# A change to a kernel

A Trainium2 kernel in raw Bass. Each change is traced through the code before it is run; then its result is given, and at the end why.

## The inputs

From the reference program:

~~~python
kernel_name = 'mk_adaln_d1_jaxref_r8_c17eb3'
~~~

The reference program's inputs, by name, type and shape:

~~~text
L0_attn_x: float32 [2, 512, 256]
L0_attn_Wq: float32 [256, 256]
L0_attn_Wk: float32 [256, 256]
L0_attn_Wv: float32 [256, 256]
L0_attn_Wo: float32 [256, 256]
L0_attn_conv_w: float32 [256, 1, 4]
L0_attn_conv_b: float32 [256]
L0_attn_Wig: float32 [256, 256]
L0_attn_big: float32 [256]
L0_attn_Wog: float32 [256, 256]
L0_attn_bog: float32 [256]
L0_attn_Wg: float32 [256, 16]
L0_attn_bg: float32 [16]
L0_attn_vnw: float32 [16]
L0_attn_vnb: float32 [16]
L0_attn_mnw: float32 [16]
L0_attn_mnb: float32 [16]
L0_attn_gnw: float32 [256]
L0_attn_gnb: float32 [256]
L0_attn_ln1w: float32 [256]
L0_attn_ln1b: float32 [256]
L0_attn_ln2w: float32 [256]
L0_attn_ln2b: float32 [256]
L0_attn_Wgate: float32 [256, 1024]
L0_attn_Wval: float32 [256, 1024]
L0_attn_Wout: float32 [1024, 256]
L0_ffn_gate_weight: float32 [16, 256]
L0_ffn_gate_up_weights: float32 [16, 352, 256]
L0_ffn_down_weights: float32 [16, 256, 176]
L0_ffn_shared_gate_up: float32 [704, 256]
L0_ffn_shared_down: float32 [256, 352]
L0_c: float32 [2, 256]
L0_wmod: float32 [256, 1536]
~~~

## The kernel

This version passes the check below. Parts that the changes do not touch are left out, as marked.

~~~python
import concourse.bass as bass
from concourse import mybir
from contextlib import ExitStack
FP32 = mybir.dt.float32
FP32R = mybir.dt.float32r
ALU = mybir.AluOpType
ACT = mybir.ActivationFunctionType
AX = mybir.AxisListType
P = 128
NB = 2
T = 512
C = 256
KC = C // P
NT = T // P
NH, HD = 16, 16
KCONV = 4
PAD = KCONV - 1
FF = 1024
NF = FF // P
NE, FE = 16, 176
NG = NE + 1
HIDDEN = NE * FE + 2 * FE
NM = -(-HIDDEN // P)
WM = 2 * KC * P + C
TOPK = 4
EPS = 1e-5
LN_HALF = -0.6931471805599453
COLS = ["ln1w", "ln1b", "cw0", "cw1", "cw2", "cw3", "cb", "big", "bg", "bog", "gnw", "gnb", "ln2w", "ln2b"]
ONCE = ["vnw", "vnb", "mnw", "mnb"]
NPAR = 2 * len(COLS) + len(ONCE)
MATS = ["q", "k", "ig", "v", "ga", "og", "o"]
LOG_SET, SILU_SET = "natural_log_exp_and_others", "silu_and_others"
LEAD = 8
NQ = NM + LEAD
SLOTS = 4
NCH_FF, NCH_OUT = 4, 2
NR = NE * FE // P
GATES = 3
ORDER = [NR, NR + 1, *range(6), NR + 2, *range(6, NR)]
def tile_of(q):
    return ORDER[q % NM]
def step_of(b, i):
    return i + LEAD * b
def gated_tile(b, i):
    return tile_of(step_of(b, i)) < NR
def gate_number(b, i):
    return sum(gated_tile(b, j) for j in range(i))
def gate_pieces(t):
    edges = sorted({t * P, (t + 1) * P, *(e * FE for e in range(NE + 1) if t * P < e * FE < (t + 1) * P)})
    return [(a // FE, a - t * P, b - t * P) for a, b in zip(edges, edges[1:])]
TENSOR_PLAN = """
    shift.0 shift.1 modulation.0 modulation.1 t1.0 q.0 t1.1 k.0 q.1 k.1 v.0 ig.0 ga.0 ssk.0 og.0 v.1 ssv.0 ig.1
    ga.1 u.0 ssk.1 mem.0 og.1 oc.0 vo.0 ssv.1 wo.0 tw.0 u.1 mem.1 oc.1 t2.0 vo.1 up.0.0 wo.1 up.0.1 tw.1
    down.0.0 up.0.2 down.0.1 up.0.3 down.0.2 up.0.4 down.0.3 t2.1 up.0.5 down.0.4 up.0.6 down.0.5 up.0.7
    down.0.6 down.0.7 up.1.0 tm.0 up.1.1 down.1.0 up.1.2 down.1.1 up.1.3 down.1.2 up.1.4 t3.0 down.1.3 up.1.5
    logits.0 down.1.4 up.1.6 down.1.5 up.1.7 wt.0 down.1.6 down.1.7 tm.1 eup.0.0 eup.0.1 edown.0.0 eup.0.2
    edown.0.1 eup.0.3 edown.0.2 t3.1 eup.0.4 edown.0.3 eup.0.5 logits.1 edown.0.4 eup.0.6 edown.0.5 wt.1 eup.0.7
    edown.0.6
"""
SCALAR_PLAN = """
    shift.0 shift.1 wsm.0 wsm.1 gate.0 wsm.2 chunk.0 chunk.1 gate.1 h1.0 q.0 h1.1 wsm.3 wsm.4 wsm.5 wsm.6 k.0
    xconv.0 v.0 q.1 k.1 ig.0 ga.0 xconv.1 og.0 rk.0 v.1 rv.0 ig.1 ga.1 sqm.0 rm.0 og.1 sqo.0 ro.0 rk.1 gated.0
    rv.1 wo.0 chunk.2 sqm.1 rm.1 chunk.3 sqo.1 chunk.4 h2.0 ro.1 gated.1 silu.0.0 chunk.5 wo.1 hid.0.0 silu.0.1
    hid.0.1 silu.0.2 hid.0.2 silu.0.3 hid.0.3 silu.0.4 hid.0.4 silu.0.5 hid.0.5 h2.1 silu.0.6 hid.0.6 silu.0.7
    hid.0.7 acc.0 silu.1.0 hid.1.0 silu.1.1 hid.1.1 silu.1.2 hid.1.2 silu.1.3 hid.1.3 silu.1.4 hid.1.4 h3.0
    silu.1.5 hid.1.5 exp.0 ehigh.0.0 silu.1.6 hid.1.6 silu.1.7 ehigh.0.1 hid.1.7 acc.1 ehigh.0.2 esilu.0.0
    ehid.0.0 ehigh.0.3 esilu.0.1 ehid.0.1 ehigh.0.4 esilu.0.2 ehid.0.2 ehigh.0.5 esilu.0.3 ehid.0.3 ehigh.0.6
    esilu.0.4 h3.1 ehid.0.4 ehigh.0.7 esilu.0.5 exp.1 ehid.0.5 ehigh.0.8 esilu.0.6 ehid.0.6 ehigh.0.9 esilu.0.7
    ehid.0.7
"""
VECTOR_PLAN = """
    var0.0 var0.1 scaled0.0 shifted.0 var1.0 scaled0.1 shifted.1 var1.1 hn1.0 vsum scaled modc hn1.1 h1lo.0
    modg.0 modg.1 h1lo.1 conv.0.0 conv.0.1 xlo.0 conv.1.0 conv.1.1 a1.0 xlo.1 gamma.0 uk.0 uv.0 mem.0 a1.1
    gamma.1 o1.0 osig.0 gated.0 uk.1 outlo.0 uv.1 wo.0 mem.1 var2.0 o1.1 osig.1 hn2.0 h2lo.0 gated.1 outlo.1
    prod.0.0 hidlo.0.0 prod.0.1 wo.1 var2.1 hidlo.0.1 prod.0.2 hidlo.0.2 prod.0.3 hidlo.0.3 hn2.1 prod.0.4
    hidlo.0.4 prod.0.5 hidlo.0.5 prod.0.6 hidlo.0.6 prod.0.7 hidlo.0.7 h2lo.1 prod.1.0 hidlo.1.0 sum3.0 gated3.0
    prod.1.1 plus_x.0 hidlo.1.1 var3.0 prod.1.2 hidlo.1.2 prod.1.3 hn3.0 hidlo.1.3 prod.1.4 hidlo.1.4 h3lo.0
    prod.1.5 lgsub.0 hidlo.1.5 topk.0 prod.1.6 hidlo.1.6 prod.1.7 hidlo.1.7 wt.0 sum3.1 gated3.1 egated.0.0
    plus_x.1 elo.0.0 var3.1 egated.0.1 elo.0.1 egated.0.2 elo.0.2 hn3.1 egated.0.3 elo.0.3 egated.0.4 h3lo.1
    elo.0.4 egated.0.5 lgsub.1 topk.1 elo.0.5 egated.0.6 elo.0.6 egated.0.7 elo.0.7 wt.1
"""
POOL_PLAN = """
    rstd.0.0 rstd.1.0 wsm.0 rstd.0.1 rstd.1.1 wsm.1 vcentre wsm.2 wsm.3 wsm.4 sqk.0 wsm.5 sqv.0 wsm.6 sqk.1
    chunk.0 chunk.1 sqq.0 sqq.1 sqv.1 chunk.2 rstd.0.2 chunk.3 chunk.4 chunk.5 rstd.1.2 rstd.0.3 elow.0 elow.1 elow.2 elow.3 rstd.1.3 elow.4 elow.5 elow.6 elow.7
"""
def plan(text):
    for step in text.split():
        name, *args = step.split(".")
        yield name, [int(a) for a in args]
def adaln_block_kernel(nc, x, cT, wmod, par, wsm, wff, wout, wgate, wmoe, sel, mats, out):
    ctx = ExitStack()
    with ctx:
        def sb(name, shape, dt=FP32):
            return ctx.enter_context(nc.sbuf_tensor(name, shape, dt))
        def sem(name):
            return ctx.enter_context(nc.semaphore(name))
        mats_sb = sb("mats_sb", [P, 3, P])
        ident, blk, cen = (mats_sb[:, i, :] for i in range(3))
        blk_eps = sb("blk_eps", [P, P])
        par_sb = sb("par_sb", [P, NPAR])
        half = sb("half", [P, NPAR])
        wg_sb = sb("wg_sb", [P, KC, NE])
        cT_sb = sb("cT_sb", [P, KC * NB])
        cs = sb("cs", [P, KC * NB])
        cB = sb("cB", [P, KC * NB, P])
        const = sb("const", [P, 6])
        mod = sb("mod", [P, NB, 4, C])
        modc = sb("modc", [P, 2 * KC, NB])
        gtmp = sb("gtmp", [P, 2, C])
        wsm_hi = sb("wsm_hi", [P, KC, len(MATS) * C], FP32R)
        wsm_lo = sb("wsm_lo", [P, KC, len(MATS) * C], FP32R)
        wff_hi = sb("wff_hi", [P, KC, 2 * FF], FP32R)
        wff_lo = sb("wff_lo", [P, KC, 2 * FF], FP32R)
        wout_hi = sb("wout_hi", [P, NF, C], FP32R)
        wout_lo = sb("wout_lo", [P, NF, C], FP32R)
        stage = sb("stage", [P, 2, 1024])
        wT = sb("wT", [NE, NB, T])
        w_rows = nc.dram_tensor("w_rows", (NB, NE, T), FP32)
        vmean = sb("vmean", [P, KC * NH])
        hm = [sb(f"hm{b}", [P, NT, C]) for b in range(NB)]
        hpad = [sb(f"hpad{b}", [P, KC, PAD + T]) for b in range(NB)]
        W = [[sb(f"w{b}_{i}", [P, KC, T]) for i in range(7)] for b in range(NB)]
        a_hi = [sb(f"a_hi{b}", [P, KC, T], FP32R) for b in range(NB)]
        a_lo = [sb(f"a_lo{b}", [P, KC, T], FP32R) for b in range(NB)]
        b_hi = [sb(f"b_hi{b}", [P, KC, T], FP32R) for b in range(NB)]
        b_lo = [sb(f"b_lo{b}", [P, KC, T], FP32R) for b in range(NB)]
        st = [sb(f"st{b}", [P, NT, 6]) for b in range(NB)]
        mv = [sb(f"mv{b}", [P, NT, 2]) for b in range(NB)]
        rr = [sb(f"rr{b}", [P, NT]) for b in range(NB)]
        top8 = [sb(f"top8{b}", [P, NT, 8]) for b in range(NB)]
        sc = [sb(f"sc{b}", [P, NT, NE + 4]) for b in range(NB)]
        rep = [sb(f"rep{b}", [P, NT, NE + 4]) for b in range(NB)]
        sums = [sb(f"sums{b}", [P, NT]) for b in range(NB)]
        wres = [sb(f"wres{b}", [P, NT, NE]) for b in range(NB)]
        gate_b = [sb(f"gate_b{b}", [P, GATES, T]) for b in range(NB)]
        PS = [ctx.enter_context(nc.psum_tensor(f"ps{i}", [P, 2, T], FP32)) for i in range(4)]
        PA = lambda b: PS[2 * b]
        PB = lambda b: PS[2 * b + 1]
        tok = lambda ps: ps[:, :, :].rearrange("p a (t c) -> p (a t) c", c=C)
        wmod_raw = [W[0][2 + i] for i in range(3)]
        wsm_raw = [W[1][3 + i] for i in range(4)]
        v_raw = wsm_raw[MATS.index("v") // 2][:, :, MATS.index("v") % 2 * C:(MATS.index("v") % 2 + 1) * C]
        def col(name, c=0, of=None):
            j = 2 * COLS.index(name) + c if name in COLS else 2 * len(COLS) + ONCE.index(name)
            return (par_sb if of is None else of)[:, j:j + 1]
        def mat(w, name, k, m):
            o = MATS.index(name) * C + m * P
            return w[:, k, o:o + P]
        f32 = lambda ap: ap.bitcast(FP32)
        S = {}
        def s(name):
            return S[name]
        for name in (
            "cT_in par_in mats_in wg_in x_again out_done "
            "cs_ready cB_ready const_ready par_half blk_eps_ready "
            "mod_shift mod_shift_sb mod_gate mod_gate_sb mod_chan modc_ready modg_ready "
            "wsm_hi_ready vsum_ready vcentred wsm_ready chunk_hi chunk_split "
            "var0 rstd0 var1 rstd1 hn_ready t1_psum h1_full h1_lo "
            "q_psum q_used sqq_ready sqk_ready sqv_ready k_psum k_used v_psum v_used conv_ready x_hi x_lo "
            "ig_psum ig_tanh ga_psum ga_tanh og_psum og_tanh a1_done gamma_ready "
            "ssk_psum rk_ready ssv_psum rv_ready u_ready uc_psum mem_ready "
            "sqm_ready ssm_psum rm_ready o1_ready oc_psum sqo_ready vo_psum ro_ready "
            "gated out_hi out_lo wo_psum wo_sb tw_psum tw_used var2 rstd2 hn2_ready t2_psum h2_full h2_lo "
            "g_psum v2_psum silu_done prod_done hid_hi hid_lo down_done acc_sb tm_psum tm_used "
            "var3 rstd3 hn3_ready t3_psum h3_full h3_lo lg_psum lg_sub exp_done wres_ready wt_psum wt_ready "
            "dve_order act_order pool_order moe_hi moe_ready msum_sb mt_psum y_ready"
# ... lines 167 to 178 left out
        CH = [("ff", i) for i in range(NCH_FF)] + [("out", i) for i in range(NCH_OUT)]
# ... lines 180 to 187 left out
        def raw_slot(j):
            return W[1][4 + j][:, :, :].rearrange("p a n -> p (a n)")[:, 0:WM]
        flat = {id(w): w[:, :, :].rearrange("p k n -> p (k n)") for w in (wsm_hi, wsm_lo)}
        def mw(w, j, o=0, n=WM):
            return flat[id(w)][:, j * WM + o:j * WM + o + n]
        def mgu(w, j, k, which):
            return mw(w, j, (2 * k + which) * P, P)
        def mdn(w, j, m):
            return mw(w, j, 2 * KC * P + m * P, P)
        block = ctx.enter_context(nc.Block())
        @block.sync
        def _(sp):
            def load_wsm(i):
                n = min(2 * C, len(MATS) * C - i * 2 * C)
                sp.dma_start(wsm_raw[i][:, :, 0:n], wsm[:, :, i * 2 * C:i * 2 * C + n]).then_inc(wsm_in[i], 16)
            def load_x(b, ready):
                sp.dma_start(tok(W[b][0]), x[b * T:(b + 1) * T, :].rearrange("(t p) c -> p t c", p=P)).then_inc(ready, 16)
            def load_wmod(i):
                sp.dma_start(wmod_raw[i][:, :, :], wmod[:, :, i * T:(i + 1) * T]).then_inc(wmod_in[i], 16)
# ... lines 207 to 211 left out
            load_x(1, x_in[1])
            load_wmod(1)
            load_wmod(2)
            load_wsm(0)
            load_wsm(1)
            load_wsm(2)
            load_wsm(3)
            sp.dma_start(wg_sb[:, :, :], wgate).then_inc(s("wg_in"), 16)
            for n, (kind, i) in enumerate(CH):
                if n >= 2:
                    sp.wait_ge(s("chunk_split"), n - 1)
                src = {"ff": lambda: wff[:, :, i * 512:(i + 1) * 512], "out": lambda: wout[:, 4 * i:4 * i + 4, :]}[kind]()
                sp.dma_start(chunk(n)[0], src).then_inc(stage_in[n % 2], 16)
            for b in range(NB):
                sp.wait_ge(s("gated"), KC * (b + 1))
                if b:
                    sp.wait_ge(s("x_again"), 16)
                load_x(b, s("x_again"))
            sp.wait_ge(s("vo_psum"), KC * NB)
            sp.wait_ge(s("o1_ready"), KC * NB)
            def load_gate(b, i):
                if not 0 <= i < NM or not gated_tile(b, i):
                    return
                n = gate_number(b, i)
                if n == 0:
                    sp.wait_ge(s("wt_ready"), b + 1)
                    sp.dma_start(w_rows[b, :, :], wT[:, b, :]).then_inc(w_rows_in[b], 16)
                    sp.wait_ge(w_rows_in[b], 16)
                if n >= GATES:
                    sp.wait_ge(s(f"mprod{b}"), n - GATES + 1)
                for e, lo, hi in gate_pieces(tile_of(step_of(b, i))):
                    sp.dma_start(gate_b[b][lo:hi, n % GATES, :],
                                 w_rows[b, e:e + 1, :].broadcast_to([hi - lo, T])).then_inc(gate_in[b][n % GATES], 16)
            for q in range(NQ):
                if q >= 2:
                    sp.wait_ge(s("moe_ready"), q - 1)
                sp.dma_start(raw_slot(q % 2), wmoe[tile_of(q), :, :]).then_inc(raw_in[q % 2], 16)
                load_gate(0, q - 1)
                load_gate(1, q - 1 - LEAD)
            load_gate(1, NM - 1)
            for b in range(NB):
                sp.wait_ge(s("y_ready"), b + 1)
                sp.dma_start(out[b * T:(b + 1) * T, :].rearrange("(t p) c -> p t c", p=P),
                             hm[b][:, :, :]).then_inc(s("out_done"), 16)
            sp.wait_ge(s("out_done"), 16 * NB)
        @block.gpsimd
        def _(pool):
            n = [0]
            def link(ins):
                ins.then_inc(s("pool_order"), 1)
                n[0] += 1
                pool.wait_ge(s("pool_order"), n[0])
            def low(lo, raw, hi):
                return nc.gpsimd.tensor_tensor(lo, raw, f32(hi), ALU.subtract)
            for i, v in enumerate((EPS, 1e-12, EPS * 1e-12, LN_HALF, 1.0, -0.5)):
                nc.gpsimd.memset(const[:, i:i + 1], v)
            for b in range(NB):
                for i in range(4):
                    nc.gpsimd.memset(sc[b][:, :, NE + i:NE + i + 1], -5.0 - i)
                last = nc.gpsimd.memset(hpad[b][:, :, 0:PAD], 0.0)
            last.then_inc(s("const_ready"), 1)
            def wsm_low(m):
                raw = wsm_raw[m // 2][:, :, (m % 2) * C:(m % 2 + 1) * C]
                pool.wait_ge(s("wsm_hi_ready"), m + 1)
                low(wsm_lo[:, :, m * C:(m + 1) * C], raw, wsm_hi[:, :, m * C:(m + 1) * C]).then_inc(s("wsm_ready"), 1)
            def centre_v():
                pool.wait_ge(s("vsum_ready"), 1)
                g = v_raw.rearrange("p k (h d) -> p k h d", d=HD)
                vm = vmean[:, :].rearrange("p (k h) -> p k h", k=KC)
                for k in range(KC):
                    last = nc.gpsimd.tensor_tensor(g[:, k], g[:, k],
                                                   vm[:, k].unsqueeze(2).broadcast_to([P, NH, HD]), ALU.subtract)
                last.then_inc(s("vcentred"), 1)
            def square(b, dst, src, given, ready):
                if b == 0:
                    pool.wait_ge(s("mod_chan"), 1)
                    pool.wait_ge(s("mod_gate"), NB)
                else:
                    pool.wait_ge(s("wsm_ready"), len(MATS))
                for c in range(KC):
                    pool.wait_ge(s(given), KC * b + c + 1)
                    nc.gpsimd.tensor_tensor(W[b][dst][:, c, :], W[b][src][:, c, :], W[b][src][:, c, :],
                                            ALU.mult).then_inc(s(ready), 1)
            def chunk_low(c):
                raw, hi, lo = chunk(c)
                pool.wait_ge(s("chunk_hi"), c + 1)
                low(lo, raw, hi).then_inc(s("chunk_split"), 1)
            def rstd(b, i):
                pool.wait_ge(s(f"var{i}"), b + 1)
                link(nc.gpsimd.tensor_scalar(rr[b][:, :], mv[b][:, :, 1], EPS, None, ALU.add))
                nc.gpsimd.tensor_tensor(rr[b][:, :], rr[b][:, :], const[:, 5:6].broadcast_to([P, NT]),
                                        ALU.pow).then_inc(s(f"rstd{i}"), 1)
            def moe_low(q):
                pool.wait_ge(s("moe_hi"), q + 1)
                low(mw(wsm_lo, q % SLOTS), raw_slot(q % 2), mw(wsm_hi, q % SLOTS)).then_inc(s("moe_ready"), 1)
            steps = {
                "sqq": lambda b: square(b, 4, 1, "q_used", "sqq_ready"),
                "sqk": lambda b: square(b, 5, 2, "k_used", "sqk_ready"),
                "sqv": lambda b: square(b, 6, 3, "v_used", "sqv_ready"),
                "wsm": wsm_low, "vcentre": centre_v, "chunk": chunk_low, "rstd": rstd, "elow": moe_low,
            }
            for name, args in plan(POOL_PLAN):
                steps[name](*args)
            for q in range(LEAD, NQ):
                moe_low(q)
        @block.scalar
        def _(act):
            n = [0]
            loaded = [None]
            def link(ins):
                ins.then_inc(s("act_order"), 1)
                n[0] += 1
                act.wait_ge(s("act_order"), n[0])
            def table(name):
                if loaded[0] != name:
                    nc.scalar.preload_act_table_set(name)
                    loaded[0] = name
            eps, tiny, epstiny, lnhalf, one = (const[:, i:i + 1] for i in range(5))
            def rsqrt(out, in_, bias, scale=1.0, bias2=0.0):
                table(LOG_SET)
                link(nc.scalar.activation(out, in_, ACT.Ln, bias=bias, scale=scale))
                return nc.scalar.activation(out, out, ACT.Exp, scale=-0.5, bias=bias2)
            table(SILU_SET)
            act.wait_ge(s("cT_in"), 16)
            nc.scalar.activation(cs[:, :], cT_sb[:, :], ACT.Silu).then_inc(s("cs_ready"), 1)
            act.wait_ge(s("const_ready"), 1)
            def to_high_and_full(b, hi, full, ps, scale, bias, ready):
                for c in range(KC):
                    nc.scalar.activation(full(c), ps[:, c, :], ACT.Identity, scale=scale(c), bias=bias(c))
                    nc.scalar.activation(hi[:, c, :], ps[:, c, :], ACT.Identity, scale=scale(c),
                                         bias=bias(c)).then_inc(s(ready), 1)
            def wsm_high(m):
# ... lines 344 to 347 left out
                nc.scalar.activation(wsm_hi[:, :, m * C:(m + 1) * C],
                                     wsm_raw[m // 2][:, :, (m % 2) * C:(m % 2 + 1) * C],
                                     ACT.Copy).then_inc(s("wsm_hi_ready"), 1)
            def shift(b):
                act.wait_ge(s("mod_shift"), b + 1)
                nc.scalar.activation(mod[:, b, 1, :], PA(b)[:, 0, C:2 * C], ACT.Identity, bias=one)
                nc.scalar.activation(mod[:, b, 0, :], PA(b)[:, 0, 0:C], ACT.Copy).then_inc(s("mod_shift_sb"), 1)
            def h1(b):
                act.wait_ge(s("par_in"), 16)
                act.wait_ge(s("t1_psum"), b + 1)
                to_high_and_full(b, a_hi[b], lambda c: hpad[b][:, c, PAD:PAD + T], PB(b),
                                 lambda c: col("ln1w", c), lambda c: col("ln1b", c), "h1_full")
            def gate(b):
                act.wait_ge(s("mod_gate"), b + 1)
                nc.scalar.activation(mod[:, b, 2:4, :], PA(b)[:, 1, :].rearrange("p (j c) -> p j c", c=C),
                                     ACT.Copy).then_inc(s("mod_gate_sb"), 1)
            def q(b):
                for m in range(KC):
                    act.wait_ge(s("q_psum"), KC * b + m + 1)
                    nc.scalar.activation(W[b][1][:, m, :], PA(b)[:, m, :], ACT.Copy).then_inc(s("q_used"), 1)
            def k(b):
                if b == 0:
                    act.wait_ge(s("mod_gate"), NB)
                for m in range(KC):
                    act.wait_ge(s("k_psum"), KC * b + m + 1)
                    nc.scalar.activation(W[b][2][:, m, :], PB(b)[:, m, :], ACT.Copy).then_inc(s("k_used"), 1)
            def xconv(b):
                table(SILU_SET)
                for c in range(KC):
                    act.wait_ge(s("conv_ready"), KC * b + c + 1)
                    link(nc.scalar.activation(W[b][0][:, c, :], W[b][0][:, c, :], ACT.Silu))
                    nc.scalar.activation(b_hi[b][:, c, :], W[b][0][:, c, :], ACT.Copy).then_inc(s("x_hi"), 1)
# ... lines 380 to 387 left out
            def tanh_half(b, dst, ps, bias, given, ready):
                table(SILU_SET)
                for c in range(KC):
                    act.wait_ge(s(given), KC * b + c + 1)
                    nc.scalar.activation(dst[:, c, :], ps[:, c, :], ACT.Tanh, scale=0.5,
                                         bias=col(bias, c, of=half)).then_inc(s(ready), 1)
            def ig(b):
                act.wait_ge(s("par_half"), 1)
                act.wait_ge(s("x_lo"), KC * (b + 1))
                tanh_half(b, W[b][0], PB(b), "big", "ig_psum", "ig_tanh")
            def ga(b):
                tanh_half(b, hpad[b][:, :, 0:T], PA(b), "bg", "ga_psum", "ga_tanh")
            def og(b):
                act.wait_ge(s("a1_done"), KC * (b + 1))
                tanh_half(b, W[b][0], PA(b), "bog", "og_psum", "og_tanh")
            def rk(b):
                table(LOG_SET)
                for c in range(KC):
                    act.wait_ge(s("ssk_psum"), KC * b + c + 1)
                    rsqrt(W[b][5][:, c, :], PB(b)[:, c, :], tiny, scale=float(HD),
                          bias2=lnhalf).then_inc(s("rk_ready"), 1)
            def rv(b):
                table(LOG_SET)
                for c in range(KC):
                    act.wait_ge(s("ssv_psum"), KC * b + c + 1)
                    rsqrt(W[b][6][:, c, :], PA(b)[:, c, :], eps).then_inc(s("rv_ready"), 1)
            def sqm(b):
                for c in range(KC):
                    act.wait_ge(s("mem_ready"), KC * b + c + 1)
                    nc.scalar.activation(W[b][5][:, c, :], W[b][3][:, c, :], ACT.Square).then_inc(s("sqm_ready"), 1)
            def rm(b):
                table(LOG_SET)
                for c in range(KC):
                    act.wait_ge(s("ssm_psum"), KC * b + c + 1)
                    rsqrt(W[b][5][:, c, :], PA(b)[:, c, :], eps).then_inc(s("rm_ready"), 1)
            def sqo(b):
                for c in range(KC):
                    act.wait_ge(s("oc_psum"), KC * b + c + 1)
                    nc.scalar.activation(W[b][6][:, c, :], PB(b)[:, c, :], ACT.Square).then_inc(s("sqo_ready"), 1)
            def ro(b):
                table(LOG_SET)
                for c in range(KC):
                    act.wait_ge(s("vo_psum"), KC * b + c + 1)
                    rsqrt(W[b][6][:, c, :], PA(b)[:, c, :], epstiny).then_inc(s("ro_ready"), 1)
            def gated(b):
                for c in range(KC):
                    act.wait_ge(s("gated"), KC * b + c + 1)
                    nc.scalar.activation(a_hi[b][:, c, :], W[b][2][:, c, :], ACT.Copy).then_inc(s("out_hi"), 1)
            def wo(b):
                for c in range(KC):
                    act.wait_ge(s("wo_psum"), KC * b + c + 1)
                    nc.scalar.activation(W[b][3][:, c, :], PA(b)[:, c, :], ACT.Copy).then_inc(s("wo_sb"), 1)
            def h2(b):
                act.wait_ge(s("t2_psum"), b + 1)
                to_high_and_full(b, b_hi[b], lambda c: W[b][3][:, c, :], PA(b),
                                 lambda c: col("ln2w", c), lambda c: col("ln2b", c), "h2_full")
            def silu(b, f):
                i = b * NF + f
                table(SILU_SET)
                act.wait_ge(s("g_psum"), i + 1)
                nc.scalar.activation(W[b][1][:, f % 2, :], PA(b)[:, 0, :], ACT.Silu).then_inc(s("silu_done"), 1)
# ... lines 449 to 454 left out
            def acc(b):
                act.wait_ge(s("h2_lo"), KC * (b + 1))
                act.wait_ge(s("down_done"), (b + 1) * NF)
                for c in range(KC):
                    nc.scalar.activation(W[b][3][:, c, :], PB(b)[:, c, :], ACT.Copy).then_inc(s("acc_sb"), 1)
            def h3(b):
                act.wait_ge(s("modc_ready"), 1)
                act.wait_ge(s("t3_psum"), b + 1)
                to_high_and_full(b, b_hi[b], lambda c: W[b][3][:, c, :], PB(b),
                                 lambda c: modc[:, KC + c, b:b + 1], lambda c: modc[:, c, b:b + 1], "h3_full")
            def exp(b):
                table(LOG_SET)
                act.wait_ge(s("lg_sub"), b + 1)
                nc.scalar.activation(rep[b][:, :, 0:NE], rep[b][:, :, 0:NE], ACT.Exp).then_inc(s("exp_done"), 1)
            def chunk_high(c):
                act.wait_ge(stage_in[c % 2], 16 * (c // 2 + 1))
                raw, hi, _ = chunk(c)
                nc.scalar.activation(hi, raw, ACT.Copy).then_inc(s("chunk_hi"), 1)
# ... lines 473 to 481 left out
            def moe_silu(b, i):
                table(SILU_SET)
                act.wait_ge(s(f"mg_psum{b}"), i + 1)
                nc.scalar.activation(W[b][1][:, i % 2, :], PS[2 * b + 1][:, 0, :], ACT.Silu).then_inc(s(f"msilu{b}"), 1)
            def moe_hid(b, i):
                act.wait_ge(s(f"mgated{b}"), i + 1)
                if i >= 2:
                    act.wait_ge(s(f"mdown{b}"), i - 1)
                nc.scalar.activation(a_hi[b][:, i % 2, :], W[b][3][:, i % 2, :], ACT.Copy).then_inc(s(f"mhi{b}"), 1)
            def moe(b, i):
                moe_silu(b, i)
                moe_hid(b, i)
            steps = {
                "wsm": wsm_high, "chunk": chunk_high, "shift": shift, "h1": h1, "gate": gate, "q": q, "k": k,
                "xconv": xconv, "v": v, "ig": ig, "ga": ga, "og": og, "rk": rk, "rv": rv, "sqm": sqm, "rm": rm,
                "sqo": sqo, "ro": ro, "gated": gated, "wo": wo, "h2": h2, "silu": silu, "hid": hid, "acc": acc,
                "h3": h3, "exp": exp, "ehigh": lambda b, q: moe_high(q), "esilu": moe_silu, "ehid": moe_hid,
# ... lines 499 to 501 left out
            def sum_out(b):
                act.wait_ge(s(f"mdown{b}"), NM)
                for c in range(KC):
                    nc.scalar.activation(W[b][0][:, c, :], PS[2 * b][:, c, :], ACT.Copy).then_inc(s("msum_sb"), 1)
# ... lines 506 to 515 left out
        def _(dve):
            n = [0]
            def done(ins):
                ins.then_inc(s("dve_order"), 1)
                n[0] += 1
                return n[0]
            def link(ins):
                dve.wait_ge(s("dve_order"), done(ins))
# ... lines 524 to 530 left out
            def normalise(b, dst, rows):
                for t in range(NT):
                    last = nc.vector.tensor_scalar(dst[:, t, :], rows[:, t, :], mv[b][:, t, 0:1], rr[b][:, t:t + 1],
                                                   ALU.subtract, ALU.mult)
                return last
            def per_token(b, i):
                return mod[:, b, i, :].unsqueeze(1).broadcast_to([P, NT, C])
            dve.wait_ge(s("const_ready"), 1)
            dve.wait_ge(s("cs_ready"), 1)
            nc.vector.tensor_copy(cB[:, :, :], cs[:, :].unsqueeze(2).broadcast_to([P, KC * NB, P])).then_inc(s("cB_ready"), 1)
            def minus_high(lo, full, hi, c, given, b, ready):
                dve.wait_ge(s(given), KC * b + c + 1)
                nc.vector.tensor_tensor(lo[:, c, :], full, f32(hi[:, c, :]), ALU.subtract).then_inc(s(ready), 1)
            def var0(b):
                dve.wait_ge(x_in[b], 16)
                stats(b, tok(W[b][0]), "var0")
# ... lines 547 to 561 left out
            def var1(b):
                dve.wait_ge(s("dve_order"), at["shifted", b])
                stats(b, hm[b], "var1")
            def hn1(b):
                dve.wait_ge(s("rstd1"), b + 1)
                normalise(b, tok(W[b][1]), hm[b]).then_inc(s("hn_ready"), 1)
            def vsum():
                dve.wait_ge(wsm_in[MATS.index("v") // 2], 16)
                vw = v_raw.rearrange("p k (h d) -> p k h d", d=HD)
                link(nc.vector.tensor_reduce(vmean[:, :].rearrange("p (k h) -> p k h", k=KC), vw, AX.X, ALU.add))
                nc.vector.tensor_scalar(vmean[:, :], vmean[:, :], 1.0 / HD, None, ALU.mult).then_inc(s("vsum_ready"), 1)
            def scaled():
                dve.wait_ge(s("par_in"), 16)
                nc.vector.tensor_scalar(half[:, :], par_sb[:, :], 0.5, None, ALU.mult).then_inc(s("par_half"), 1)
                dve.wait_ge(s("mats_in"), 16)
                nc.vector.tensor_scalar(blk_eps[:, :], blk, EPS * HD, None, ALU.mult).then_inc(s("blk_eps_ready"), 1)
# ... lines 578 to 583 left out
            def h1lo(b):
                for c in range(KC):
                    minus_high(a_lo[b], hpad[b][:, c, PAD:PAD + T], a_hi[b], c, "h1_full", b, "h1_lo")
# ... lines 587 to 597 left out
            def xlo(b):
                for c in range(KC):
                    minus_high(b_lo[b], W[b][0][:, c, :], b_hi[b], c, "x_hi", b, "x_lo")
# ... lines 601 to 606 left out
            def gamma(b):
                dve.wait_ge(s("ga_tanh"), KC * (b + 1))
                nc.vector.tensor_scalar(hpad[b][:, :, 0:T], hpad[b][:, :, 0:T], 0.5, 0.5,
                                        ALU.mult, ALU.add).then_inc(s("gamma_ready"), 1)
            def modg(b):
# ... lines 612 to 614 left out
                g = mod[:, b, 2:4, :]
                link(nc.vector.tensor_scalar(gtmp[:, :, :], g, 0.0, 2.0, ALU.is_ge, ALU.mult))
                link(nc.vector.tensor_scalar(gtmp[:, :, :], gtmp[:, :, :], -1.0, None, ALU.add))
                link(nc.vector.tensor_tensor(g, g, gtmp[:, :, :], ALU.mult))
                nc.vector.scalar_tensor_tensor(g, g, 0.25, gtmp[:, :, :], ALU.max, ALU.mult).then_inc(s("modg_ready"), 1)
            def uk(b):
                for c in range(KC):
                    dve.wait_ge(s("a1_done"), KC * b + c + 1)
                    dve.wait_ge(s("rk_ready"), KC * b + c + 1)
                    done(nc.vector.tensor_tensor(W[b][2][:, c, :], W[b][2][:, c, :], W[b][5][:, c, :], ALU.mult))
# ... lines 625 to 633 left out
            def mem(b):
                dve.wait_ge(s("gamma_ready"), b + 1)
                for c in range(KC):
                    dve.wait_ge(s("uc_psum"), KC * b + c + 1)
                    nc.vector.tensor_tensor_scan(W[b][3][:, c, :], hpad[b][:, c, 0:T], PB(b)[:, c, :], 0.0,
                                                 ALU.mult, ALU.add).then_inc(s("mem_ready"), 1)
            def o1(b):
# ... lines 641 to 648 left out
            def osig(b):
                dve.wait_ge(s("og_tanh"), KC * (b + 1))
                done(nc.vector.tensor_scalar(W[b][0][:, :, :], W[b][0][:, :, :], 0.5, 0.5, ALU.mult, ALU.add))
            def gated(b):
                at = [0] * KC
                for c in range(KC):
                    dve.wait_ge(s("ro_ready"), KC * b + c + 1)
                    at[c] = done(nc.vector.scalar_tensor_tensor(W[b][2][:, c, :], PB(b)[:, c, :], col("gnw", c),
                                                                W[b][6][:, c, :], ALU.mult, ALU.mult))
                    dve.wait_ge(s("dve_order"), at[c])
                    nc.vector.scalar_tensor_tensor(W[b][2][:, c, :], W[b][2][:, c, :], col("gnb", c),
                                                   W[b][0][:, c, :], ALU.add, ALU.mult).then_inc(s("gated"), 1)
            def outlo(b):
                for c in range(KC):
                    minus_high(a_lo[b], W[b][2][:, c, :], a_hi[b], c, "out_hi", b, "out_lo")
            def wo(b):
                dve.wait_ge(s("tw_psum"), b + 1)
                nc.vector.tensor_tensor(hm[b][:, :, :], hm[b][:, :, :], tok(PB(b)), ALU.add).then_inc(s("tw_used"), 1)
            def var2(b):
                dve.wait_ge(s("tw_used"), b + 1)
                stats(b, hm[b], "var2")
            def hn2(b):
                dve.wait_ge(s("rstd2"), b + 1)
                normalise(b, tok(W[b][1]), hm[b]).then_inc(s("hn2_ready"), 1)
            def h2lo(b):
                for c in range(KC):
                    minus_high(b_lo[b], W[b][3][:, c, :], b_hi[b], c, "h2_full", b, "h2_lo")
# ... lines 676 to 681 left out
            def hidlo(b, f):
                i = b * NF + f
                dve.wait_ge(s("hid_hi"), i + 1)
                nc.vector.tensor_tensor(a_lo[b][:, f % 2, :], W[b][2][:, f % 2, :], f32(a_hi[b][:, f % 2, :]),
                                        ALU.subtract).then_inc(s("hid_lo"), 1)
            def sum3(b):
                dve.wait_ge(s("tm_psum"), b + 1)
                nc.vector.tensor_tensor(hm[b][:, :, :], hm[b][:, :, :], tok(PA(b)), ALU.add).then_inc(s("tm_used"), 1)
            def gated3(b):
                dve.wait_ge(s("tm_used"), b + 1)
                dve.wait_ge(s("modg_ready"), b + 1)
                at["gated3", b] = done(nc.vector.tensor_tensor(hm[b][:, :, :], hm[b][:, :, :], per_token(b, 2),
                                                               ALU.mult))
            def plus_x(b):
                dve.wait_ge(s("x_again"), 16 * (b + 1))
                dve.wait_ge(s("dve_order"), at["gated3", b])
                at["x", b] = done(nc.vector.tensor_tensor(hm[b][:, :, :], hm[b][:, :, :], tok(W[b][0]), ALU.add))
            def var3(b):
                dve.wait_ge(s("dve_order"), at["x", b])
                stats(b, hm[b], "var3")
            def hn3(b):
                dve.wait_ge(s("rstd3"), b + 1)
                normalise(b, tok(W[b][1]), hm[b]).then_inc(s("hn3_ready"), 1)
            def h3lo(b):
                for c in range(KC):
                    minus_high(b_lo[b], W[b][3][:, c, :], b_hi[b], c, "h3_full", b, "h3_lo")
# ... lines 708 to 730 left out
            def weights_out(b):
                dve.wait_ge(s("wt_psum"), b + 1)
                nc.vector.tensor_copy(wT[:, b, :], PB(b)[0:NE, 0, :]).then_inc(s("wt_ready"), 1)
            def moe_gated(b, i):
                j, up_bank = i % 2, PS[2 * b + 1][:, 1, :]
# ... lines 736 to 748 left out
            def moe_lo(b, i):
                j = i % 2
                dve.wait_ge(s(f"mhi{b}"), i + 1)
                nc.vector.tensor_tensor(a_lo[b][:, j, :], W[b][3][:, j, :], f32(a_hi[b][:, j, :]),
                                        ALU.subtract).then_inc(s(f"mlo{b}"), 1)
            def moe(b, i):
                moe_gated(b, i)
                moe_lo(b, i)
# ... lines 757 to 765 left out
            def finish(b):
                dve.wait_ge(s("mt_psum"), b + 1)
                link(nc.vector.tensor_tensor(tok(W[b][2]), tok(PS[2 * b + 1]), per_token(b, 3), ALU.mult))
                nc.vector.tensor_tensor(hm[b][:, :, :], hm[b][:, :, :], tok(W[b][2]), ALU.add).then_inc(s("y_ready"), 1)
            for q in range(LEAD, NQ):
                if q < NM:
                    moe(0, q)
                moe(1, q - LEAD)
                if q == NM + 1:
                    finish(0)
            finish(1)
        @block.tensor
        def _(pe):
            mm = nc.tensor.matmul
            def product(out, w_hi, w_lo, r_hi, r_lo, hi_in, lo_in, ready, start=True, stop=True, by_k=False):
                kk = range(len(r_hi))
                def high(m, k):
                    mm(out(m), w_hi(k, m), r_hi[k], start=start and k == 0, stop=False)
                    mm(out(m), w_lo(k, m), r_hi[k], start=False, stop=False)
                if by_k:
                    for k in kk:
                        hi_in(k)
                        for m in range(KC):
                            high(m, k)
                for m in range(KC):
                    if not by_k:
                        for k in kk:
                            if m == 0:
                                hi_in(k)
                            high(m, k)
                    for k in kk:
                        if m == 0:
                            lo_in(k)
                        last = mm(out(m), w_hi(k, m), r_lo[k], start=False, stop=stop and k == kk[-1])
                    if ready:
                        last.then_inc(s(ready), 1)
                return last
            def small(name, b, out, hi, lo, hi_ready, lo_ready, ready, by_k=False):
                pe.wait_ge(s("wsm_ready"), MATS.index(name) + 1)
                product(lambda m: out[:, m, :], lambda k, m: mat(wsm_hi, name, k, m),
                        lambda k, m: mat(wsm_lo, name, k, m),
                        [hi[:, k, :] for k in range(KC)], [lo[:, k, :] for k in range(KC)],
                        lambda k: pe.wait_ge(s(hi_ready), KC * b + k + 1),
                        lambda k: pe.wait_ge(s(lo_ready), KC * b + k + 1), ready, by_k=by_k)
            def to_channels(out, rows):
                for c in range(KC):
                    for t in range(NT):
                        last = nc.tensor.transpose(out[:, c, t * P:(t + 1) * P], rows[:, t, c * P:(c + 1) * P], ident)
                return last
            def to_tokens(out, chans, given):
                for c in range(KC):
                    given(c)
                    for t in range(NT):
                        last = nc.tensor.transpose(out[:, t, c * P:(c + 1) * P], chans[:, c, t * P:(t + 1) * P], ident)
                return last
            cB4 = cB[:, :, :].rearrange("p (k b) m -> p k b m", b=NB)
            def shift(b):
                pe.wait_ge(s("cB_ready"), 1)
                pe.wait_ge(wmod_in[0], 16)
                for k in range(KC):
                    last = mm(PA(b)[:, 0, :], cB4[:, k, b, :], wmod_raw[0][:, k, :], start=k == 0, stop=k == KC - 1)
                last.then_inc(s("mod_shift"), 1)
            def t1(b):
                pe.wait_ge(s("mats_in"), 16)
                pe.wait_ge(s("hn_ready"), b + 1)
                to_channels(PB(b), tok(W[b][1])).then_inc(s("t1_psum"), 1)
            def modulation(b):
                pe.wait_ge(wmod_in[1], 16)
                pe.wait_ge(wmod_in[2], 16)
                if b == 0:
                    pe.wait_ge(s("mod_shift_sb"), 1)
                    for j in range(2 * KC):
                        part = wmod_raw[1][:, :, C + j * P:C + (j + 1) * P] if j < KC else \
                            wmod_raw[2][:, :, (j - KC) * P:(j - KC + 1) * P]
                        for k in range(KC):
                            last = mm(PA(0)[:, 0, j * NB:(j + 1) * NB], part[:, k, :], cs[:, k * NB:(k + 1) * NB],
                                      start=k == 0, stop=k == KC - 1)
                    last.then_inc(s("mod_chan"), 1)
                for g, part in enumerate((wmod_raw[1][:, :, 0:C], wmod_raw[2][:, :, C:2 * C])):
                    for k in range(KC):
                        last = mm(PA(b)[:, 1, g * C:(g + 1) * C], cB4[:, k, b, :], part[:, k, :],
                                  start=k == 0, stop=k == KC - 1)
                last.then_inc(s("mod_gate"), 1)
            def q(b):
                pe.wait_ge(s("mod_gate_sb"), b + 1)
                pe.wait_ge(s("modc_ready"), 1)
                small("q", b, PA(b), a_hi[b], a_lo[b], "h1_full", "h1_lo", "q_psum", by_k=True)
            def k(b):
                small("k", b, PB(b), a_hi[b], a_lo[b], "h1_full", "h1_lo", "k_psum")
            def v(b):
                pe.wait_ge(s("q_used"), KC * (b + 1))
                small("v", b, PA(b), a_hi[b], a_lo[b], "h1_full", "h1_lo", "v_psum")
            def ig(b):
                pe.wait_ge(s("k_used"), KC * (b + 1))
                small("ig", b, PB(b), b_hi[b], b_lo[b], "x_hi", "x_lo", "ig_psum", by_k=True)
            def ga(b):
                pe.wait_ge(s("v_used"), KC * (b + 1))
                small("ga", b, PA(b), b_hi[b], b_lo[b], "x_hi", "x_lo", "ga_psum")
            def ssk(b):
                for c in range(KC):
                    pe.wait_ge(s("ig_tanh"), KC * b + c + 1)
                    pe.wait_ge(s("sqk_ready"), KC * b + c + 1)
                    mm(PB(b)[:, c, :], blk, W[b][5][:, c, :], start=True, stop=True).then_inc(s("ssk_psum"), 1)
            def og(b):
                pe.wait_ge(s("ga_tanh"), KC * (b + 1))
                small("og", b, PA(b), b_hi[b], b_lo[b], "x_hi", "x_lo", "og_psum")
            def ssv(b):
                for c in range(KC):
                    pe.wait_ge(s("og_tanh"), KC * b + c + 1)
                    pe.wait_ge(s("sqv_ready"), KC * b + c + 1)
                    mm(PA(b)[:, c, :], blk, W[b][6][:, c, :], start=True, stop=True).then_inc(s("ssv_psum"), 1)
            def u(b):
                for c in range(KC):
                    pe.wait_ge(s("rk_ready"), KC * b + c + 1)
                    pe.wait_ge(s("u_ready"), KC * b + c + 1)
                    mm(PB(b)[:, c, :], cen, W[b][3][:, c, :], start=True, stop=True).then_inc(s("uc_psum"), 1)
            def mem(b):
                for c in range(KC):
                    pe.wait_ge(s("rv_ready"), KC * b + c + 1)
                    pe.wait_ge(s("sqm_ready"), KC * b + c + 1)
                    mm(PA(b)[:, c, :], blk, W[b][5][:, c, :], start=True, stop=True).then_inc(s("ssm_psum"), 1)
            def oc(b):
                for c in range(KC):
                    pe.wait_ge(s("mem_ready"), KC * b + c + 1)
                    pe.wait_ge(s("o1_ready"), KC * b + c + 1)
                    mm(PB(b)[:, c, :], cen, W[b][3][:, c, :], start=True, stop=True).then_inc(s("oc_psum"), 1)
            def vo(b):
                pe.wait_ge(s("blk_eps_ready"), 1)
                for c in range(KC):
                    pe.wait_ge(s("sqq_ready"), KC * b + c + 1)
                    pe.wait_ge(s("rm_ready"), KC * b + c + 1)
                    mm(PA(b)[:, c, :], blk_eps[:, :], W[b][4][:, c, :], start=True, stop=False)
                    pe.wait_ge(s("sqo_ready"), KC * b + c + 1)
                    mm(PA(b)[:, c, :], blk, W[b][6][:, c, :], start=False, stop=True).then_inc(s("vo_psum"), 1)
            def wo(b):
                pe.wait_ge(s("ro_ready"), KC * (b + 1))
                small("o", b, PA(b), a_hi[b], a_lo[b], "out_hi", "out_lo", "wo_psum", by_k=True)
            def tw(b):
                pe.wait_ge(s("gated"), KC * (b + 1))
                to_tokens(tok(PB(b)), W[b][3],
                          lambda c: pe.wait_ge(s("wo_sb"), KC * b + c + 1)).then_inc(s("tw_psum"), 1)
            def t2(b):
                pe.wait_ge(s("hn2_ready"), b + 1)
                to_channels(PA(b), tok(W[b][1])).then_inc(s("t2_psum"), 1)
            def ff_down(b, f):
                i = b * NF + f
                pe.wait_ge(s("chunk_split"), NCH_FF + 1 + f // 4)
                product(lambda m: PB(b)[:, m, :], lambda k, m: wout_hi[:, f, m * P:(m + 1) * P],
                        lambda k, m: wout_lo[:, f, m * P:(m + 1) * P],
                        [a_hi[b][:, f % 2, :]], [a_lo[b][:, f % 2, :]],
                        lambda k: pe.wait_ge(s("hid_hi"), i + 1), lambda k: pe.wait_ge(s("hid_lo"), i + 1),
                        None, start=f == 0, stop=f == NF - 1, by_k=True).then_inc(s("down_done"), 1)
            def half_ff(b, f, which, ready):
                o = (2 * f + which) * P
                out = PA(b)[:, which, :]
                for k in range(KC):
                    mm(out, wff_hi[:, k, o:o + P], b_hi[b][:, k, :], start=k == 0, stop=False)
                    mm(out, wff_lo[:, k, o:o + P], b_hi[b][:, k, :], start=False, stop=False)
                if f == 0 and which == 0:
                    pe.wait_ge(s("h2_lo"), KC * (b + 1))
                for k in range(KC):
                    last = mm(out, wff_hi[:, k, o:o + P], b_lo[b][:, k, :], start=False, stop=k == KC - 1)
                last.then_inc(s(ready), 1)
            def ff_up(b, f):
# ... lines 930 to 935 left out
                    pe.wait_ge(s("silu_done"), i)
                half_ff(b, f, 0, "g_psum")
                if f:
                    pe.wait_ge(s("prod_done"), i)
                half_ff(b, f, 1, "v2_psum")
            def tm(b):
                to_tokens(tok(PA(b)), W[b][3],
                          lambda c: pe.wait_ge(s("acc_sb"), KC * b + c + 1)).then_inc(s("tm_psum"), 1)
            def t3(b):
                pe.wait_ge(s("hn3_ready"), b + 1)
                to_channels(PB(b), tok(W[b][1])).then_inc(s("t3_psum"), 1)
            def logits(b):
                pe.wait_ge(s("wg_in"), 16)
                pe.wait_ge(s("h3_full"), KC * (b + 1))
                pe.wait_ge(s("tm_used"), b + 1)
                for t in range(NT):
                    for k in range(KC):
                        last = mm(tok(PA(b))[:, t, 0:NE], W[b][3][:, k, t * P:(t + 1) * P], wg_sb[:, k, :],
                                  start=k == 0, stop=k == KC - 1)
                last.then_inc(s("lg_psum"), 1)
            def weights_out(b):
                pe.wait_ge(s("wres_ready"), b + 1)
                for t in range(NT):
                    last = nc.tensor.transpose(PB(b)[0:NE, 0, t * P:(t + 1) * P], wres[b][:, t, :], ident)
                last.then_inc(s("wt_psum"), 1)
            def moe_half(b, slot, which):
                bank = PS[2 * b + 1][:, which, :]
                for k in range(KC):
                    mm(bank, mgu(wsm_hi, slot, k, which), b_hi[b][:, k, :], start=k == 0, stop=False)
                    mm(bank, mgu(wsm_lo, slot, k, which), b_hi[b][:, k, :], start=False, stop=False)
                    last = mm(bank, mgu(wsm_hi, slot, k, which), b_lo[b][:, k, :], start=False, stop=k == KC - 1)
                return last
            def moe_up(b, i):
                q = step_of(b, i)
                if i == 0:
                    pe.wait_ge(s("h3_lo"), KC * (b + 1))
                    pe.wait_ge(s("wt_ready"), b + 1)
                    pe.wait_ge(s("chunk_split"), len(CH))
                pe.wait_ge(s("moe_ready"), q + 1)
                if i:
                    pe.wait_ge(s(f"msilu{b}"), i)
                moe_half(b, q % SLOTS, 0).then_inc(s(f"mg_psum{b}"), 1)
                if i:
                    pe.wait_ge(s(f"mgated{b}"), i)
                moe_half(b, q % SLOTS, 1).then_inc(s(f"mu_psum{b}"), 1)
            def moe_down(b, i):
                slot, j = step_of(b, i) % SLOTS, i % 2
                pe.wait_ge(s(f"mhi{b}"), i + 1)
                for m in range(KC):
                    mm(PS[2 * b][:, m, :], mdn(wsm_hi, slot, m), a_hi[b][:, j, :], start=i == 0, stop=False)
                    mm(PS[2 * b][:, m, :], mdn(wsm_lo, slot, m), a_hi[b][:, j, :], start=False, stop=False)
                pe.wait_ge(s(f"mlo{b}"), i + 1)
                for m in range(KC):
                    last = mm(PS[2 * b][:, m, :], mdn(wsm_hi, slot, m), a_lo[b][:, j, :], start=False, stop=i == NM - 1)
                last.then_inc(s(f"mdown{b}"), 1)
            steps = {
                "shift": shift, "t1": t1, "modulation": modulation, "q": q, "k": k, "v": v, "ig": ig, "ga": ga,
                "ssk": ssk, "og": og, "ssv": ssv, "u": u, "mem": mem, "oc": oc, "vo": vo, "wo": wo, "tw": tw, "t2": t2,
                "up": ff_up, "down": ff_down, "tm": tm, "t3": t3, "logits": logits, "wt": weights_out,
                "eup": moe_up, "edown": moe_down,
            }
            for name, args in plan(TENSOR_PLAN):
                steps[name](*args)
            moe_up(0, LEAD)
            moe_down(0, LEAD - 1)
            moe_up(1, 0)
            for q in range(LEAD + 1, NM):
                moe_down(0, q - 1)
                moe_up(0, q)
                moe_down(1, q - 1 - LEAD)
                moe_up(1, q - LEAD)
            moe_down(0, NM - 1)
            for q in range(NM, NQ):
                moe_up(1, q - LEAD)
                moe_down(1, q - 1 - LEAD)
                if q == NM + 1:
                    to_tokens(tok(PS[1]), W[0][0], lambda c: pe.wait_ge(s("msum_sb"), c + 1)).then_inc(s("mt_psum"), 1)
            moe_down(1, NM - 1)
            to_tokens(tok(PS[3]), W[1][0], lambda c: pe.wait_ge(s("msum_sb"), KC + c + 1)).then_inc(s("mt_psum"), 1)
def kernel(**inputs):
    import numpy as np
    import concourse.bacc as bacc
    from concourse.bass_utils import run_bass_kernel_spmd
    a = {k.replace("L0_", ""): np.asarray(v) for k, v in inputs.items()}
    f = np.float32
    def rows(w):
        return np.ascontiguousarray(w.reshape(-1, P, w.shape[1]).transpose(1, 0, 2))
    per_channel = {
        "ln1w": a["attn_ln1w"], "ln1b": a["attn_ln1b"], "cb": a["attn_conv_b"], "big": a["attn_big"],
        "bg": np.repeat(a["attn_bg"], HD), "bog": a["attn_bog"], "gnw": a["attn_gnw"], "gnb": a["attn_gnb"],
        "ln2w": a["attn_ln2w"], "ln2b": a["attn_ln2b"],
        **{f"cw{k}": a["attn_conv_w"][:, 0, k] for k in range(KCONV)},
    }
    par = np.concatenate([per_channel[n].reshape(KC, P).T for n in COLS]
                         + [np.tile(a["attn_" + n], P // HD)[:, None] for n in ONCE], axis=1)
    wsm = rows(np.concatenate([a["attn_Wq"], a["attn_Wk"], a["attn_Wig"], a["attn_Wv"],
                               np.repeat(a["attn_Wg"], HD, axis=1), a["attn_Wog"], a["attn_Wo"]], axis=1))
    gv = np.stack([a["attn_Wgate"].reshape(C, NF, P), a["attn_Wval"].reshape(C, NF, P)], axis=2)
    wff = rows(gv.reshape(C, 2 * FF))
    wout = rows(a["attn_Wout"])
    gu, sg = a["ffn_gate_up_weights"], a["ffn_shared_gate_up"]
    fill = NM * P - HIDDEN
    gate = np.concatenate([gu[:, :FE].reshape(-1, C), sg[:2 * FE], np.zeros((fill, C), f)])
    up = np.concatenate([gu[:, FE:].reshape(-1, C), sg[2 * FE:], np.zeros((fill, C), f)])
    down = np.concatenate([a["ffn_down_weights"].transpose(0, 2, 1).reshape(-1, C), a["ffn_shared_down"].T,
                           np.zeros((fill, C), f)])
    g = np.stack([gate, up]).reshape(2, NM, P, KC, P).transpose(1, 4, 3, 0, 2).reshape(NM, P, 2 * KC * P)
    wmoe = np.concatenate([g, down.reshape(NM, P, C)], axis=2)
    unit = np.minimum(np.arange(NM * P) // FE, NE)
    sel = np.tile((unit[None, :] == np.arange(NG)[:, None]).astype(f), (3, 1))
    head = np.arange(P) // HD
    block_mean = ((head[:, None] == head[None, :]) / HD).astype(f)
    mats = np.stack([np.eye(P, dtype=f), block_mean, np.eye(P, dtype=f) - block_mean], axis=1)
# ... lines 1049 to 1056 left out
    args = [nc.dram_tensor(k, v.shape, FP32, kind="ExternalInput").ap() for k, v in arrays.items()]
    args.append(nc.dram_tensor("out", (NB * T, C), FP32, kind="ExternalOutput").ap())
# ... lines 1059 to 1062 left out
~~~

## The check

Each version is built for the chip and then run in the instruction-level simulator with its race detector on. The run must end, and the outputs must be finite and agree with the reference within bounds. A version can fail by a data race, a semaphore race, a deadlock, NaN or inf, wrong values, a read of memory that it has not written, or a refusal by the build. The simulator fills memory that was never written with NaN and refuses most reads of bytes that still belong to an earlier tile.

## Change 1, to the kernel above

~~~diff
--- before.py
+++ after.py
@@ -49,7 +49,7 @@
     edges = sorted({t * P, (t + 1) * P, *(e * FE for e in range(NE + 1) if t * P < e * FE < (t + 1) * P)})
     return [(a // FE, a - t * P, b - t * P) for a, b in zip(edges, edges[1:])]
 TENSOR_PLAN = """
-    shift.0 shift.1 modulation.0 modulation.1 t1.0 q.0 t1.1 k.0 q.1 k.1 v.0 ig.0 ga.0 ssk.0 og.0 v.1 ssv.0 ig.1
+    warm.3 shift.0 shift.1 modulation.0 modulation.1 warm.5 t1.0 q.0 t1.1 k.0 q.1 k.1 v.0 ig.0 ga.0 ssk.0 og.0 v.1 ssv.0 ig.1
     ga.1 u.0 ssk.1 mem.0 og.1 oc.0 vo.0 ssv.1 wo.0 tw.0 u.1 mem.1 oc.1 t2.0 vo.1 up.0.0 wo.1 up.0.1 tw.1
     down.0.0 up.0.2 down.0.1 up.0.3 down.0.2 up.0.4 down.0.3 t2.1 up.0.5 down.0.4 up.0.6 down.0.5 up.0.7
     down.0.6 down.0.7 up.1.0 tm.0 up.1.1 down.1.0 up.1.2 down.1.1 up.1.3 down.1.2 up.1.4 t3.0 down.1.3 up.1.5
@@ -107,6 +107,7 @@
         mod = sb("mod", [P, NB, 4, C])
         modc = sb("modc", [P, 2 * KC, NB])
         gtmp = sb("gtmp", [P, 2, C])
+        zero = gtmp[:, :, :].rearrange("p a c -> p (a c)")
         wsm_hi = sb("wsm_hi", [P, KC, len(MATS) * C], FP32R)
         wsm_lo = sb("wsm_lo", [P, KC, len(MATS) * C], FP32R)
         wff_hi = sb("wff_hi", [P, KC, 2 * FF], FP32R)
@@ -265,6 +266,7 @@
                 return nc.gpsimd.tensor_tensor(lo, raw, f32(hi), ALU.subtract)
             for i, v in enumerate((EPS, 1e-12, EPS * 1e-12, LN_HALF, 1.0, -0.5)):
                 nc.gpsimd.memset(const[:, i:i + 1], v)
+            nc.gpsimd.memset(gtmp[:, :, :], 0.0)
             for b in range(NB):
                 for i in range(4):
                     nc.gpsimd.memset(sc[b][:, :, NE + i:NE + i + 1], -5.0 - i)
@@ -819,6 +821,10 @@
                         last = nc.tensor.transpose(out[:, t, c * P:(c + 1) * P], chans[:, c, t * P:(t + 1) * P], ident)
                 return last
             cB4 = cB[:, :, :].rearrange("p (k b) m -> p k b m", b=NB)
+            def warm(n):
+                pe.wait_ge(s("const_ready"), 1)
+                for i in range(n):
+                    mm(PB(1)[:, 0, :], zero[:, 0:P], zero[:, :], start=True, stop=True)
             def shift(b):
                 pe.wait_ge(s("cB_ready"), 1)
                 pe.wait_ge(wmod_in[0], 16)
@@ -989,7 +995,7 @@
                     last = mm(PS[2 * b][:, m, :], mdn(wsm_hi, slot, m), a_lo[b][:, j, :], start=False, stop=i == NM - 1)
                 last.then_inc(s(f"mdown{b}"), 1)
             steps = {
-                "shift": shift, "t1": t1, "modulation": modulation, "q": q, "k": k, "v": v, "ig": ig, "ga": ga,
+                "warm": warm, "shift": shift, "t1": t1, "modulation": modulation, "q": q, "k": k, "v": v, "ig": ig, "ga": ga,
                 "ssk": ssk, "og": og, "ssv": ssv, "u": u, "mem": mem, "oc": oc, "vo": vo, "wo": wo, "tw": tw, "t2": t2,
                 "up": ff_up, "down": ff_down, "tm": tm, "t3": t3, "logits": logits, "wt": weights_out,
                 "eup": moe_up, "edown": moe_down,
~~~

### Trace

1. Hunks in order.
   - TENSOR_PLAN: `warm.3` goes before `shift.0`, and `warm.5` goes between `modulation.1` and `t1.0`.
   - `zero` is a [128, 512] view of `gtmp` [P, 2, C], FP32. No bytes are added.
   - Pool: a memset of `gtmp` is added between the `const` memsets and the `sc`/`hpad` memsets.
   - PE: `warm(n)` waits on `const_ready` >= 1, then issues n matmuls into `PB(1)[:, 0, :]`, that is PS[3], first bank.
   - The `steps` table gains the key `warm`.

2. Names and parsing. `plan` splits `warm.3` into name `warm` and args [3], so `warm(3)` runs its loop for i = 0, 1, 2, and `warm(5)` for i = 0..4. `warm` is defined before `steps`. `zero` is set in the outer body right after `gtmp`, before the blocks use it. All names resolve.

3. Operand rules. The stationary operand `zero[:, 0:P]` is [128, 128], the moving operand `zero[:, :]` is [128, 512], and both are FP32 in SBUF. The output is 128 x 512 fp32, which is 2048 bytes, exactly one bank. `gtmp` has C = 256, so `p a c -> p (a c)` is contiguous with 512 elements. `shift` already has the same shapes: `mm(PA(b)[:, 0, :], cB4[:, k, b, :], wmod_raw[0][:, k, :], ...)` has N = T = 512 with FP32 operands. The Pool memset targets SBUF, which that engine can write.

4. Is `gtmp` written before `warm.3` reads it? The increment is on the last `hpad` memset (b = 1): `last.then_inc(s("const_ready"), 1)`. The `gtmp` memset precedes it on Pool. The Trainium skill says of GPSIMD that Q7 cores are not a barrier to each other between instructions, but that each core takes its own share in turn and an instruction completes only when all eight are done. So completion of the last memset covers every core's share of the `gtmp` memset. `pe.wait_ge(s("const_ready"), 1)` then orders the read. The semaphore has one increment, 0 to 1, so no other increment can meet that wait.

5. Can the wait block? Nothing in Pool's queue before that increment waits: the memsets come first, and `plan(POOL_PLAN)` starts after them. PE is held only until they finish. No cycle arises.

6. Does another writer of `gtmp` collide with the PE reads? `modg` on DVE has `link(nc.vector.tensor_scalar(gtmp[:, :, :], g, 0.0, 2.0, ...))`. Its inputs come from `gate(0)` on Activation, which needs only `mod_gate` >= 1, reached at the end of `modulation.0`. `warm.5` runs after `modulation.1`. By that path alone `modg.0` could overwrite `gtmp` while `warm.5` reads it. The waits at the head of `modg` are left out, so another path is needed.

7. VECTOR_PLAN reads `... hn1.1 h1lo.0 modg.0 modg.1 ...`. `h1lo(0)` calls `minus_high(..., "h1_full", ...)`, with `dve.wait_ge(s(given), KC * b + c + 1)`: values 1 and 2. `h1_full` rises in Activation's `h1(0)` after `act.wait_ge(s("t1_psum"), b + 1)`, value 1. `t1_psum` rises on the last transpose of `t1(0)`, issued on PE after the five warm matmuls. The Trainium skill states for TensorE that matmuls start and complete in program order, and a transpose is a matmul. So `t1_psum` = 1 means `warm.5` is done with `gtmp`, and DVE reaches `modg.0` only after waiting on its descendant. The suspicion of step 6 is closed by the wait in `minus_high`. `modg.1` is later still.

8. The opposite order: Pool's memset against DVE's first `gtmp` write. DVE begins with `dve.wait_ge(s("const_ready"), 1)`, so the memset cannot wipe `modg` results. `modg` writes `gtmp` in full before reading it, so the zeros leak nowhere.

9. PS[3], first bank: who else uses it then? `shift` and `modulation` write PA(0) = PS[0] and PA(1) = PS[2]. Activation's `shift` and `gate` read PA only. `h1(1)`, the first printed reader of PB(1), waits on `t1_psum` >= 2, set by `t1.1`, after both warms on PE. So no Activation or DVE access is live on that bank during the warms.

10. Are values altered? Each warm has `start=True, stop=True` and writes 0. `t1.1` then transposes over both banks of PB(1); even an add onto the bank would be onto zero. No accumulation group is open in PS[3] during either warm, so clearing its bits breaks none.

11. Left-out lines: `modc`, `chunk` and `stats` bodies are partly unseen; no printed line shows them touching `gtmp`, and the verdict rests on printed lines.

12. Weighing: no fault is found. The riskiest new access is the `warm.5` read of `gtmp` against `modg.0`; it is closed by `h1lo.0` waiting on `h1_full`, downstream of `t1.0`. The forecast is that the version passes.

Verdict before the run: it passes the check (chance of passing: 94 in 100).

### Result

The version passed the check. It also gave the right result on a Trainium2 chip.

## Why change 1 passed

A near version failed with a data race:

~~~text
RaceCondition: Single-core race (core 0)
WRITE(gtmp) without proper synchronization with prior op READ(gtmp) which is PE instruction #37, but this WRITE is only synchronized with PE instructions through #36.
Prior Instruction I-2079 :  PE Matmult wait:S[const_ready]>=1 out=[dt.float32@ps3_set:[[1024, 128], [1, 512]]] in=[dt.float32@gtmp_set:[[512, 128], [1, 512]], dt.float32@gtmp_set:[[512, 128], [1, 128]]] start_tensor_calc=True stop_tensor_calc=True tile_size=(128, 128) tile_position=(0, 0) 
[cut]
~~~

From that version to this one:

~~~diff
--- before.py
+++ after.py
@@ -50,5 +50,5 @@
     return [(a // FE, a - t * P, b - t * P) for a, b in zip(edges, edges[1:])]
 TENSOR_PLAN = """
-    warm.3 shift.0 shift.1 modulation.0 modulation.1 warm.5 t1.0 warm.1 q.0 t1.1 k.0 q.1 k.1 v.0 ig.0 ga.0 ssk.0 og.0 v.1 ssv.0 ig.1
+    warm.3 shift.0 shift.1 modulation.0 modulation.1 warm.5 t1.0 q.0 t1.1 k.0 q.1 k.1 v.0 ig.0 ga.0 ssk.0 og.0 v.1 ssv.0 ig.1
     ga.1 u.0 ssk.1 mem.0 og.1 oc.0 vo.0 ssv.1 wo.0 tw.0 u.1 mem.1 oc.1 t2.0 vo.1 up.0.0 wo.1 up.0.1 tw.1
     down.0.0 up.0.2 down.0.1 up.0.3 down.0.2 up.0.4 down.0.3 t2.1 up.0.5 down.0.4 up.0.6 down.0.5 up.0.7
~~~

The weak point is `gtmp`. PE reads it as `zero` in the warm matmuls, and DVE overwrites it in `modg`. The printed `modg` lines contain no wait on the warm matmuls, and its head is left out. The printed order runs through `t1.0`: `to_channels(PB(b), tok(W[b][1])).then_inc(s("t1_psum"), 1)` is queued after `warm.5`. Activation's `h1(0)` waits for `t1_psum` and raises `h1_full`. `h1lo.0`, just before `modg.0` in `VECTOR_PLAN`, waits for that in `minus_high`. The Trainium skill states that matmuls complete in program order, so `t1_psum` at 1 covers everything PE queued before it.

The near version adds `warm.1` after `t1.0`. Counting PE matmuls and transposes gives 3 (`warm.3`) + 4 (two shifts) + 12 (`modulation.0`) + 4 (`modulation.1`) + 5 (`warm.5`) + 8 (`t1.0`) = 36. `warm.1` is therefore #37, the unsynchronized READ in the message, while the WRITE is covered only through #36, the last transpose of `t1.0`. The message, as far as it is printed, does not name the writing instruction; likely it is the first `tensor_scalar` of `modg.0`. The rule, from the code and the message: a completion signal protects only reads queued on PE before it. The near version on a chip: not run.

The trace in hindsight. Step 7 decided it: it followed `h1lo.0` back through `h1_full` and `t1_psum` to a transpose queued behind `warm.5`. The message's #36 matches the end of `t1.0`, which confirms that chain as the cover. Steps 6 and 11 rested on left-out lines, the head of `modg` among them. The simulator pass settles the doubt there for the simulator: no unordered `gtmp` access remained. The near message suggests that the unseen head adds no wait reaching past #36. The separate chip run gave the right result.

To carry over. When added PE matmuls borrow a buffer that another engine later overwrites, check that every borrowed read is queued before the PE instruction whose semaphore that writer waits on, directly or through another engine.
